# A change to a kernel

A Trainium2 kernel in Tile. Each change is traced through the code before it is run; then its result is given, and at the end why.

## The inputs

From the reference program:

~~~python
kernel_name = 'mk_sandwich_d2_jaxref_r8_7ec8b8'
~~~

The reference program's inputs, by name, type and shape:

~~~text
L0_attn_x: float32 [16, 256, 128]
L0_attn_in_proj_w: float32 [128, 512]
L0_attn_conv_w: float32 [256, 4]
L0_attn_conv_b: float32 [256]
L0_attn_x_proj_w: float32 [256, 40]
L0_attn_dt_proj_w: float32 [8, 256]
L0_attn_dt_proj_b: float32 [256]
L0_attn_A_log: float32 [256, 16]
L0_attn_D_param: float32 [256]
L0_attn_out_proj_w: float32 [256, 128]
L0_ffn_wq: float32 [128, 128]
L0_ffn_bq: float32 [128]
L0_ffn_wk: float32 [128, 128]
L0_ffn_bk: float32 [128]
L0_ffn_wv: float32 [128, 128]
L0_ffn_bv: float32 [128]
L0_ffn_wo: float32 [128, 128]
L0_ffn_bo: float32 [128]
L0_ffn_ln1_g: float32 [128]
L0_ffn_ln1_b: float32 [128]
L0_ffn_ln2_g: float32 [128]
L0_ffn_ln2_b: float32 [128]
L0_ffn_wr: float32 [128, 8]
L0_ffn_w1: float32 [8, 128, 512]
L0_ffn_b1: float32 [8, 512]
L0_ffn_w2: float32 [8, 512, 128]
L0_ffn_b2: float32 [8, 128]
L1_attn_W_qkv: float32 [128, 384]
L1_attn_b_qkv: float32 [384]
L1_attn_W_out: float32 [128, 128]
L1_attn_b_out: float32 [128]
L1_ffn_wqkv: float32 [2, 128, 1536]
L1_ffn_q_scale: float32 [2, 64]
L1_ffn_k_scale: float32 [2, 64]
L1_ffn_wo: float32 [2, 512, 128]
L1_ffn_ln_g: float32 [2, 128]
L1_ffn_ln_b: float32 [2, 128]
L1_ffn_w1: float32 [2, 128, 682]
L1_ffn_b1: float32 [2, 682]
L1_ffn_w2: float32 [2, 341, 128]
L1_ffn_b2: float32 [2, 128]
~~~

## The kernel

This version passes the check below. Parts that the changes do not touch are left out, as marked.

~~~python
from contextlib import ExitStack
import numpy as np
import concourse.bass as bass
import concourse.tile as tile
from concourse import mybir
from concourse._compat import with_exitstack
F32 = mybir.dt.float32
F32R = mybir.dt.float32r
BF16 = mybir.dt.bfloat16
I32 = mybir.dt.int32
AF = mybir.ActivationFunctionType
ALU = mybir.AluOpType
AX = mybir.AxisListType
PSUM = bass.MemoryType.PSUM
EPS = 1e-5
def host_constants():
    c = {}
    p = np.arange(128)
    sel8 = np.zeros((128, 8, 128), np.float32)
    for gi in range(8):
        for col in range(128):
            sel8[:, gi, col] = ((p % 64) // 8 == gi) & ((p % 8) == col // 16)
# ... lines 23 to 28 left out
    c["c_iota8"] = np.tile(np.arange(8, dtype=np.float32), (128, 1))
# ... lines 30 to 32 left out
    c["c_off2"] = np.tile(np.array([[1, -1], [0, 1023]], np.float32), (128, 1, 1))
# ... lines 34 to 49 left out
    def ok(qi):
        win = qi // 64
        return (k <= qi) & (qi <= k + 64) & (k // 64 <= win) & (k // 64 >= win - 1)
# ... lines 53 to 68 left out
    rt = np.tile(rot.reshape(256, 2, 2, 64).transpose(3, 1, 2, 0), (2, 1, 1, 1))
# ... lines 70 to 78 left out
def sandwich_kernel(ctx, tc, t, stages=(1, 2, 3, 4, 5), NU=8):
    nc = tc.nc
    V, A, G, T, S = nc.vector, nc.scalar, nc.gpsimd, nc.tensor, nc.sync
    C = 1024
    per = ctx.enter_context(tc.tile_pool(name="per", bufs=1))
    dram = ctx.enter_context(tc.tile_pool(name="dram", bufs=1, space=bass.MemoryType.DRAM))
    def ldc(pool, name, shape, src, eng=None):
        x = pool.tile(shape, F32, tag=name, name=name)
        (eng or S).dma_start(x, src)
        return x
    def column(pool, name, src):
        return ldc(pool, name, [128, 1], src.rearrange("(p o) -> p o", o=1))
    A.preload_act_table_set("natural_log_exp_and_others")
    X = per.tile([128, 32, 128], F32, tag="X", name="X")
# ... lines 93 to 96 left out
    LG = per.tile([128, 32, 8], F32, tag="LG", name="LG")
    IX = per.tile([128, 32, 2], F32, tag="IX", name="IX")
    LC = per.tile([128, 32, 2], F32, tag="LC", name="LC")
    MX = per.tile([128, 32, 2], F32, tag="MX", name="MX")
    iot = ldc(per, "iot", [128, 8], t["c_iota8"])
    cnt16 = per.tile([128, 16], F32, tag="cnt16", name="cnt16")
    V.memset(cnt16, 0.0)
    x2d = dram.tile([128, 32, 128], F32, tag="x2d", name="x2d")
    bufs = [dram.tile([8 * C, 128], F32, tag=f"buf{j}", name=f"buf{j}") for j in range(2)]
    ybuf = dram.tile([8 * C, 128], F32, tag="ybuf", name="ybuf")
    scat = []
    def rsqrt_eps(pool, var, n, tag, clip=False, shape=None):
        ve = pool.tile([128, n], F32, tag=tag + "ve", name=tag + "ve")
        if clip:
            vv = ve.rearrange("p (a b c d) -> p a b c d", b=shape[1], c=shape[2], d=shape[3]) if shape else ve
            V.tensor_scalar(vv, var, 1e-24, None, ALU.max)
        else:
            V.tensor_scalar(ve, var, EPS, None, ALU.add)
        y = pool.tile([128, n], F32, tag=tag + "y", name=tag + "y")
        A.activation(y, ve, AF.Ln)
        A.activation(y, y, AF.Exp, scale=-0.5)
        q = pool.tile([128, n], F32, tag=tag + "q", name=tag + "q")
        V.tensor_tensor(q, y, y, ALU.mult)
        V.scalar_tensor_tensor(q, q, -0.5, ve, ALU.mult, ALU.mult)
        r = pool.tile([128, n], F32, tag=tag + "r", name=tag + "r")
        V.scalar_tensor_tensor(r, q, 1.5, y, ALU.add, ALU.mult)
        return r
    def row_stats(pool, srcs, tag):
        n = len(srcs)
        st = pool.tile([128, n, 6], F32, tag=tag + "st", name=tag + "st")
        mv = pool.tile([128, n, 2], F32, tag=tag + "mv", name=tag + "mv")
        for i, s in enumerate(srcs):
            V.bn_stats(st[:, i, :], s)
            V.bn_aggr(mv[:, i, :], st[:, i, :])
        return mv
    def scale_shift(pool, mv, r, n, tag):
        s = pool.tile([128, n], F32, tag=tag + "ss", name=tag + "ss")
        V.scalar_tensor_tensor(s, mv[:, :, 0], -1.0, r, ALU.mult, ALU.mult)
        return s
    def ln_coeffs(pool, srcs, tag):
        mv = row_stats(pool, srcs, tag)
        r = rsqrt_eps(pool, mv[:, :, 1], len(srcs), tag)
        return r, scale_shift(pool, mv, r, len(srcs), tag), mv
    def g_affine(out, in_, scale, shift):
        G.tensor_scalar(out, in_, scale, shift, ALU.mult, ALU.add)
    def transposes(dst, srcs):
        for i, s in enumerate(srcs):
            T.transpose(dst[:, 128 * i:128 * i + 128], s, ident)
    def pipeline(parts):
        steps = sorted(((a + (b - a) * i / n, k) for k, (a, b, n, _) in enumerate(parts) for i in range(n)))
        for _, k in steps:
            next(parts[k][3], None)
        for p in parts:
            assert next(p[3], "end") == "end"
    def phase1():
        with ExitStack() as pc:
            w = pc.enter_context(tc.tile_pool(name="mw", bufs=1))
            psg = pc.enter_context(tc.tile_pool(name="psg", bufs=2, space=PSUM))
            psy = pc.enter_context(tc.tile_pool(name="psy", bufs=1, space=PSUM))
            psm = pc.enter_context(tc.tile_pool(name="psm", bufs=1, space=PSUM))
            pss = pc.enter_context(tc.tile_pool(name="pss", bufs=2, space=PSUM))
            psa = pc.enter_context(tc.tile_pool(name="psa", bufs=2, space=PSUM))
            def ld(name, shape, src, eng=None):
                return ldc(w, name, shape, src, eng)
            def wt(name, shape, dt=F32):
                return w.tile(shape, dt, tag=name, name=name)
            setup = tc.tile_pool(name="mset", bufs=1)
            sp = setup.__enter__()
            inw = ldc(sp, "inw", [128, 512], t["L0_attn_in_proj_w"], A)
            cwb = ldc(sp, "cwb", [128, 256, 4], t["L0_attn_conv_w"].rearrange("d k -> (d k)").partition_broadcast(128), A)
            convb = ld("convb", [128, 2], t["L0_attn_conv_b"].rearrange("(c p) -> p c", p=128))
            xpw = ld("xpw", [128, 2, 40], t["L0_attn_x_proj_w"].rearrange("(c p) k -> p c k", p=128), A)
            dtw = ldc(sp, "dtw", [128, 256], t["c_zero"])
            for r0 in (0, 64):
                S.dma_start(dtw[r0:r0 + 8, :], t["L0_attn_dt_proj_w"])
            dtb = ld("dtb", [128, 2], t["L0_attn_dt_proj_b"].rearrange("(c p) -> p c", p=128))
            Dp = ld("Dp", [128, 2], t["L0_attn_D_param"].rearrange("(c p) -> p c", p=128))
            alog = ldc(sp, "alog", [32, 128], t["L0_attn_A_log"].rearrange("(g l) n -> g (l n)", l=8))
            outw = ld("outw", [128, 2, 128], t["L0_attn_out_proj_w"].rearrange("(c p) m -> p c m", p=128))
            selT = ld("selT", [128, 4, 32], t["c_selT"])
            sel8f = ldc(sp, "sel8f", [128, 8, 128], t["c_sel8"], A)
            sel8 = wt("sel8", [128, 8, 128], F32R)
            V.tensor_copy(sel8, sel8f)
            wc = sp.tile([128, 4, 256], F32, tag="wc", name="wc")
            for k in range(4):
                V.tensor_tensor(wc[:, k, :], inw[:, 0:256], cwb[:, :, k], ALU.mult)
            def split(name, shape, src):
                hi, lo = wt(name + "h", shape, F32R), wt(name + "l", shape, F32R)
                A.copy(hi, src)
                V.tensor_tensor(lo, src, hi, ALU.subtract)
                return hi, lo
            wcs = split("wc", [128, 4, 256], wc)
            wzs = split("wz", [128, 256], inw[:, 256:512])
            dtws = split("dtw", [128, 256], dtw)
            selBf = ldc(sp, "selBf", [128, 2, 128], t["c_selB"])
            selB = wt("selB", [128, 2, 128], F32R)
            V.tensor_copy(selB, selBf)
            zf = ldc(sp, "zf", [128, 256], t["c_zero"])
            pjs = []
            for i in range(2):
                d = wt(f"pj{i}", [128, 512], F32R)
                for q in range(2):
                    V.tensor_copy(d[:, 256 * q:256 * q + 256], zf)
                pjs.append(d)
            pa = psm.tile([128, 512], F32, tag="m", name="pa")
            T.transpose(pa[:, 0:32], alog, ident[0:32, 0:32])
            aneg = wt("aneg", [128, 32])
            A.activation(aneg, pa[:, 0:32], AF.Exp)
            V.tensor_scalar(aneg, aneg, -1.0, None, ALU.mult)
            das = []
            for i in range(3):
                d = wt(f"da{i}", [128, 2, 256])
                G.memset(d, 0.0)
                das.append(d)
            xT, xL = (wt(nm, [128, 2, 259], F32R) for nm in ("xT", "xL"))
            for d in (xT, xL):
                V.tensor_copy(d[:, :, 0:3], zf[:, 0:6].rearrange("p (b t) -> p b t", b=2))
            aw = {nm: ld("aw" + nm, [128, 128], t["L0_ffn_w" + nm], A) for nm in "qkvo"}
            l1g, l1b = column(w, "l1g", t["L0_ffn_ln1_g"]), column(w, "l1b", t["L0_ffn_ln1_b"])
            l2g, l2b = column(w, "l2g", t["L0_ffn_ln2_g"]), column(w, "l2b", t["L0_ffn_ln2_b"])
            bcol = {nm: column(w, "ab" + nm, t["L0_ffn_b" + nm]) for nm in "qkv"}
            bo_bc = ld("bo_bc", [128, 128], t["L0_ffn_bo"].partition_broadcast(128))
            wr = ld("wr", [128, 8], t["L0_ffn_wr"])
            SC = 8 ** -0.5
            pb = psm.tile([128, 512], F32, tag="m", name="pb")
            for i, nm in enumerate("qkv"):
                T.matmul(pb[:, i:i + 1], aw[nm], l1b, start=True, stop=True)
            for i, nm in enumerate("qkv"):
                V.tensor_tensor(bcol[nm], bcol[nm], pb[:, i:i + 1], ALU.add)
            V.tensor_scalar(bcol["q"], bcol["q"], SC, None, ALU.mult)
            V.tensor_scalar(aw["q"], aw["q"], l1g, SC, ALU.mult, ALU.mult)
            V.tensor_scalar(aw["k"], aw["k"], l1g, None, ALU.mult)
            V.tensor_scalar(aw["v"], aw["v"], l1g, None, ALU.mult)
            onesf = wt("onesf", [128, 128])
            V.memset(onesf, 1.0)
            bvx, l2x = sp.tile([128, 128], F32, tag="bvx", name="bvx"), sp.tile([128, 128], F32, tag="l2x", name="l2x")
            V.tensor_scalar(bvx, onesf, bcol["v"], None, ALU.mult)
            V.tensor_scalar(l2x, onesf, l2b, None, ALU.mult)
            pb2 = psa.tile([128, 512], F32, tag="a", name="pb2")
            T.matmul(pb2[:, 0:128], bvx, aw["o"], start=True, stop=True)
            T.matmul(pb2[:, 128:136], l2x, wr, start=True, stop=True)
            V.tensor_tensor(bo_bc, bo_bc, pb2[:, 0:128], ALU.add)
            br_bc = wt("br_bc", [128, 8])
            V.tensor_copy(br_bc, pb2[:, 128:136])
            V.tensor_scalar(wr, wr, l2g, None, ALU.mult)
            Qzs, K4s = [], []
            for i in range(5):
                d = wt(f"QK{i}", [128, 4, 4, 256] if i < 2 else [128, 4, 256])
                G.memset(d, 0.0)
                (Qzs if i < 2 else K4s).append(d)
            e2 = wt("e2", [32, 16], F32R)
            V.tensor_copy(e2, ldc(sp, "e2f", [32, 16], t["c_e2"]))
            VXs = []
            for i in range(3):
                vx = wt(f"VX{i}", [128, 2, 16, 32])
                G.memset(vx, 0.0)
                G.memset(vx[:, :, :, 8:9], 1.0)
                VXs.append(vx)
            tri = ld("tri", [128, 128], t["c_tri"])
            sc0 = ld("sc0", [128, 16, 5], t["c_scan0"])
            off2 = ld("off2", [128, 2, 2], t["c_off2"])
            zt = wt("zt", [128, 1, 128])
            G.memset(zt, 0.0)
            for b in bufs:
                for q in range(8):
                    S.dma_start(b[C * q:C * q + C, :].rearrange("(p i) d -> p i d", p=128), zt.to_broadcast([128, 8, 128]))
            setup.__exit__(None, None, None)
            fk = pc.enter_context(tc.tile_pool(name="fk", bufs=2))
            ak = pc.enter_context(tc.tile_pool(name="ak", bufs=2))
            sm = pc.enter_context(tc.tile_pool(name="sm", bufs=2))
            nda = [0]
            def ft(name, shape=None, dt=F32, bufs=3):
                return fk.tile(shape or [128, 512], dt, tag="ftmp" if dt == F32 else "ftmpr", bufs=bufs, name=name)
            fronts = {}
            def front(u):
# ... lines 272 to 276 left out
                pT = psm.tile([128, 512], F32, tag="m", name="pT")
# ... lines 278 to 282 left out
                xz = fk.tile([128, 4, 512], F32, tag="xz", name="xz")
                for c in range(4):
                    px = psm.tile([128, 2, 256], F32, tag="m", name="px")
                    cs = slice(128 * (c % 2), 128 * (c % 2) + 128)
                    taps = [(wcs, k, slice(k, k + 256)) for k in range(4)] if c < 2 else [(wzs, None, slice(3, 259))]
                    mms = []
                    for (wh, wl), k, ts in taps:
                        wh, wl = (x[:, cs] if k is None else x[:, k, cs] for x in (wh, wl))
                        mms += [(wh, xT[:, :, ts]), (wh, xL[:, :, ts]), (wl, xT[:, :, ts])]
                    for n, (a, b) in enumerate(mms):
                        T.matmul(px, a, b, start=(n == 0), stop=(n == len(mms) - 1))
                    if c < 2:
                        A.activation(xz[:, c, :], px.rearrange("p b t -> p (b t)"), AF.Identity, bias=convb[:, c:c + 1])
                    else:
                        A.copy(xz[:, c, :], px.rearrange("p b t -> p (b t)"))
                    yield
                A.activation(xz, xz, AF.Silu)
                tc.keep_in_program_order(A.preload_act_table_set("natural_log_exp_and_others"))
                pd = psm.tile([128, 512], F32, tag="m", name="pd")
# ... lines 302 to 308 left out
                for i, nm in enumerate("BC"):
                    pb = psm.tile([128, 512], F32, tag="m", name="pb" + nm)
                    T.matmul(pb, selB[:, i, :], pj, start=True, stop=True)
                    rp = fk.tile([128, 512], F32, tag="rep" + nm, name="rep" + nm)
                    A.copy(rp, pb)
                    rep.append(rp)
                    yield
                stk = {}
                for dc in range(2):
                    pe = psm.tile([128, 512], F32, tag="m", name="pe")
                    for n, x in enumerate(dtws):
                        T.matmul(pe, x[:, 128 * dc:128 * dc + 128], pj, start=(n == 0), stop=(n == 1))
                    b = dtb[:, dc:dc + 1]
# ... lines 322 to 329 left out
                    for nm, src in (("t", dt), ("u", du)):
                        for h in range(2):
                            k = fk.tile([128, 512], F32R, tag=f"st{nm}{h}", bufs=2, name=f"st{nm}{h}")
                            r0 = slice(64 * h, 64 * h + 64)
                            A.copy(k[64 * h:64 * h + 64], src[r0])
                            if h == 0:
                                V.tensor_tensor(k[64:128], src[r0], k[0:64], ALU.subtract)
                            else:
                                V.tensor_tensor(k[0:64], src[r0], k[64:128], ALU.subtract)
                            stk[nm, dc, h] = k
                        yield
                fronts[u] = xz, rep, stk
            def loop(u):
                xz, rep, stk = fronts.pop(u)
                Xu = X[:, 4 * u:4 * u + 4, :]
                yg = fk.tile([128, 2, 512], F32, tag="yg", bufs=1, name="yg")
                for dc in range(2):
                    py = psy.tile([128, 512], F32, tag="y", name="py")
                    for j in range(4):
                        hcs = []
                        for ct in range(4):
                            gl = ct * 4 + j
                            g, half, gi = dc * 16 + gl, gl // 8, gl % 8
                            p1 = psg.tile([128, 2, 256], F32, tag="g", name="p1")
# ... lines 354 to 357 left out
                            p2 = psg.tile([128, 512], F32, tag="g", name="p2")
                            T.matmul(p2, sel8[:, gi, :], stk["u", dc, half], start=True, stop=True)
                            hh = fk.tile([128, 512], F32, tag="h", bufs=5, name="hh")
                            V.tensor_tensor(hh, p2, rep[0], ALU.mult)
                            V.tensor_tensor_scan(hh, da.rearrange("p b t -> p (b t)"), hh, 0.0, ALU.mult, ALU.add)
                            G.tensor_tensor(hh, hh, rep[1], ALU.mult)
                            hcs.append(hh)
                            yield
                        for ct in range(4):
# ... lines 367 to 369 left out
                po = psy.tile([128, 4, 128], F32, tag="y", name="po")
# ... lines 371 to 374 left out
                lno = fk.tile([128, 4, 128], F32, tag="h", bufs=5, name="lno")
# ... lines 376 to 378 left out
            def at(name, shape=None, tag=None, dt=F32, bufs=2):
                return ak.tile(shape or [128, 256], dt, tag=tag or name, bufs=bufs, name=name)
            def pa(name, shape):
                return psa.tile(shape, F32, tag="a", name=name)
            heads = {}
            def attn_qkv(b):
                Qz, K4 = Qzs[b % 2], K4s[b % 3]
                Xb = X[:, 2 * b:2 * b + 2, :]
                r, s, mv = ln_coeffs(sm, [Xb[:, i, :] for i in range(2)], "c")
                v2 = sm.tile([128, 2], F32, tag="v2", name="v2")
                V.tensor_tensor(v2, mv[:, :, 1], r, ALU.mult)
                V.tensor_tensor(v2, v2, r, ALU.mult)
                r1 = rsqrt_eps(sm, v2, 2, "d")
                rr = sm.tile([128, 2, 2], F32, tag="rr", name="rr")
                V.tensor_tensor(rr[:, 0, :], r, r1, ALU.mult)
                V.tensor_tensor(rr[:, 1, :], s, r1, ALU.mult)
                rs = sm.tile([128, 2, 2], F32, tag="rs1", bufs=5, name="rs1")
                V.tensor_copy(rs[:, 0, :], r)
                V.tensor_copy(rs[:, 1, :], s)
                hn = at("hn", [128, 2, 128], "atmp")
                for i in range(2):
                    A.activation(hn[:, i, :], Xb[:, i, :], AF.Identity, scale=rr[:, 0, i:i + 1], bias=rr[:, 1, i:i + 1])
                ph = pa("ph", [128, 256])
                transposes(ph, [hn[:, i, :] for i in range(2)])
                hT = at("hT", None, "atmp")
                A.copy(hT, ph)
                yield
                VX = VXs[b % 3]
                pq = pa("pq", [128, 2, 256])
                for i, nm in enumerate("qk"):
                    T.matmul(pq[:, i, :], aw[nm], hT, start=True, stop=True)
                hi = at("hi", [128, 2, 256], "qhi", F32R, 1)
                lo = at("lo", [128, 2, 256], "qlo", F32R, 1)
                for i, nm in enumerate("qk"):
                    A.activation(hi[:, i, :], pq[:, i, :], AF.Identity, bias=bcol[nm])
                for i, nm in enumerate("qk"):
                    V.scalar_tensor_tensor(lo[:, i, :], pq[:, i, :], bcol[nm], hi[:, i, :], ALU.add, ALU.subtract)
                yield
                for i, nm in enumerate("qk"):
                    sd = dram.tile([16, 3, 8, 256], F32, tag="sd" + nm, bufs=2, name="sd" + nm)
                    for j, x in enumerate((hi, lo, hi) if i == 0 else (hi, hi, lo)):
                        S.dma_start(sd[:, j], x[:, i, :].bitcast(F32))
                    for r_ in range(4):
                        rows = slice(32 * r_, 32 * r_ + 24)
                        S.dma_start(Qz[rows, r_] if i == 0 else K4[rows], sd.rearrange("(g r) j d t -> r (j d) g t", r=4)[r_])
                    yield
                pv = pa("pv", [128, 2, 128])
                for i in range(2):
                    T.matmul(pv[:, i, :], hT[:, 128 * i:128 * i + 128], aw["v"], start=True, stop=True)
                A.copy(VX[:, :, :, 0:8], pv.rearrange("p i (h d) -> p i h d", h=16))
                heads[b] = Qz.bitcast(F32R), K4.bitcast(F32R), rs
            def attn_max(b):
                Qz, K4, rs = heads[b]
                nmx = sm.tile([128, 2, 4, 4], F32, tag="nmx", name="nmx")
                for i in range(2):
                    for r_ in range(4):
                        for g in (0, 2):
                            pS = pss.tile([128, 2, 256], F32, tag="s", name="pS")
                            for k in range(2):
                                T.matmul(pS[:, k, :], Qz[:, r_, g + k, 128 * i:128 * i + 128], K4[:, g + k, :], start=True, stop=True)
                            V.tensor_reduce(nmx[:, i, g:g + 2, r_], pS, AX.X, ALU.max, negate=True)
                            yield
                nm2 = sm.tile([128, 2, 16, 2], F32R, tag="nm2", name="nm2")
                nmf = nmx.rearrange("p i g r -> p i (g r)")
                V.tensor_copy(nm2[:, :, :, 0], nmf)
                V.tensor_tensor(nm2[:, :, :, 1], nmf, nm2[:, :, :, 0], ALU.subtract)
                pm = pa("pm", [32, 256])
                transposes(pm, [nm2[:, i].rearrange("p h j -> p (h j)").bitcast(F32) for i in range(2)])
                mT = at("mT", [32, 256], "mT", F32R)
                A.copy(mT, pm)
                heads[b] = Qz, K4, rs, mT
            def attn_out(b, H2s):
                ho = 2 * (b % 2)
                if ho == 0:
                    H2s[b // 2] = ak.tile([128, 4, 128], F32, tag="H2", name="H2")
                H2 = H2s[b // 2]
                Qz, K4, rs, mT = heads.pop(b)
                VX = VXs[b % 3]
                ogs = [at("og", [128, 2, 256]) for _ in range(2)]
                for g in range(4):
                    po = pa("po", [128, 256])
                    es = []
                    for r_ in range(4):
                        pS = pss.tile([128, 2, 256], F32, tag="s", name="pST")
                        for kt in range(2):
                            T.matmul(pS[:, kt, :], K4[:, g, 128 * kt:128 * kt + 128], Qz[:, r_, g, :], start=True, stop=False)
                            h = 4 * g + r_
                            T.matmul(pS[:, kt, :], e2[:, h:h + 1].to_broadcast([32, 128]), mT, start=False, stop=True)
                        e = ak.tile([128, 2, 256], F32, tag="E", bufs=5, name="E")
                        A.activation(e, pS, AF.Exp)
                        es.append(e)
                        yield
                    for kt in range(2):
                        for r_ in range(4):
                            T.matmul(po[32 * r_:32 * r_ + 32, :], VX[:, kt, 4 * g + r_, :], es[r_][:, kt, :], start=(kt == 0), stop=(kt == 1))
                    A.copy(ogs[g // 2][:, g % 2, :], po)
                    yield
                o = at("o", [128, 2, 16, 8], "otmp")
                for i in range(2):
                    pt = pa("pt", [128, 16, 32])
                    for g in range(4):
                        T.transpose(pt[:, 4 * g:4 * g + 4, :].rearrange("p r k -> p (r k)"), ogs[g // 2][:, g % 2, 128 * i:128 * i + 128], ident)
                    rc = sm.tile([128, 16], F32, tag="rc", name="rc")
                    V.reciprocal(rc, pt[:, :, 8])
                    V.tensor_tensor(o[:, i], pt[:, :, 0:8], rc[:, :, None].to_broadcast([128, 16, 8]), ALU.mult)
                pt2 = pa("pt2", [128, 256])
                transposes(pt2, [o[:, i].rearrange("p h d -> p (h d)") for i in range(2)])
                oT = at("oT", None, "otmp")
                A.copy(oT, pt2)
                yield
                xnb = at("xnb", [128, 2, 128], bufs=1)
                for i in range(2):
                    g_affine(xnb[:, i, :], X[:, 2 * b + i, :], rs[:, 0, i:i + 1], rs[:, 1, i:i + 1])
                G.tensor_tensor(xnb, xnb, bo_bc[:, None, :].to_broadcast([128, 2, 128]), ALU.add)
                pw = pa("pw", [128, 2, 128])
                for i in range(2):
                    T.matmul(pw[:, i, :], oT[:, 128 * i:128 * i + 128], aw["o"], start=True, stop=True)
                X2 = at("X2", [128, 2, 128], "otmp")
                V.tensor_tensor(X2, pw, xnb, ALU.add)
                S.dma_start(x2d[:, 2 * b:2 * b + 2, :], X2)
                yield
                r, s, _ = ln_coeffs(sm, [X2[:, i, :] for i in range(2)], "e")
                for i in range(2):
                    g_affine(H2[:, ho + i, :], X2[:, i, :], r[:, i:i + 1], s[:, i:i + 1])
                p3 = pa("p3", [128, 256])
                transposes(p3, [H2[:, ho + i, :] for i in range(2)])
                h2T = at("h2T", None, "otmp")
                A.copy(h2T, p3)
                pl = pa("pl", [128, 2, 8])
                for i in range(2):
                    T.matmul(pl[:, i, :], h2T[:, 128 * i:128 * i + 128], wr, start=True, stop=True)
                V.tensor_tensor(LG[:, 2 * b:2 * b + 2, :], pl, br_bc[:, None, :].to_broadcast([128, 2, 8]), ALU.add)
            def route(u, H2s):
                H2 = H2s.pop(u)
                us = slice(4 * u, 4 * u + 4)
                io = iot[:, None, :].to_broadcast([128, 4, 8])
                oh = sm.tile([128, 4, 2, 8], F32, tag="oh", name="oh")
                lg = LG[:, us, :]
                for j in range(2):
                    mx, ix = MX[:, us, j], IX[:, us, j]
                    V.tensor_reduce(mx, lg, AX.X, ALU.max)
                    q = sm.tile([128, 4, 8], F32, tag="rq", name="rq")
                    V.tensor_tensor(q, lg, mx[:, :, None].to_broadcast([128, 4, 8]), ALU.is_equal)
                    V.scalar_tensor_tensor(q, q, -8.0, io, ALU.mult, ALU.add)
                    V.tensor_reduce(ix, q, AX.X, ALU.min)
                    V.tensor_tensor(oh[:, :, j, :], q, ix[:, :, None].to_broadcast([128, 4, 8]), ALU.is_equal)
                    if j == 0:
                        lg = sm.tile([128, 4, 8], F32, tag="lg2", name="lg2")
                        V.scalar_tensor_tensor(lg, oh[:, :, 0, :], -3e38, LG[:, us, :], ALU.mult, ALU.add)
                ixs, lcs = IX[:, us, :], LC[:, us, :]
                V.tensor_scalar(ixs, ixs, 8.0, None, ALU.add)
                ohf = oh.rearrange("p i j e -> p (i j e)")
                pp = psa.tile([128, 2, 4, 16], F32, tag="a", name="pp")
                T.matmul(pp[:, 0].rearrange("p i e -> p (i e)"), tri, ohf, start=True, stop=True)
                T.matmul(pp[:, 1].rearrange("p i e -> p (i e)"), onesf, ohf, start=True, stop=True)
                arr = sm.tile([128, 16, 5], F32, tag="arr", name="arr")
                V.tensor_copy(arr[:, :, 0], cnt16)
                V.tensor_copy(arr[:, :, 1:5], pp[:, 1].rearrange("p i e -> p e i"))
                inc = sm.tile([128, 16, 5], F32, tag="inc", name="inc")
                V.tensor_tensor_scan(inc.rearrange("p e i -> p (e i)"), sc0.rearrange("p e i -> p (e i)"), arr.rearrange("p e i -> p (e i)"), 0.0, ALU.mult, ALU.add)
                V.tensor_copy(cnt16, inc[:, :, 4])
                loc = sm.tile([128, 4, 16], F32, tag="loc", name="loc")
                V.tensor_tensor(loc, pp[:, 0], inc[:, :, 0:4].rearrange("p e i -> p i e"), ALU.add)
                V.tensor_tensor(loc, loc, oh.rearrange("p i j e -> p i (j e)"), ALU.mult)
                V.tensor_reduce(lcs, loc.rearrange("p i (j e) -> p i j e", j=2), AX.X, ALU.add)
                v = sm.tile([128, 4, 2], F32, tag="rv", name="rv")
                V.tensor_scalar(v, lcs, float(C), -65536.0, ALU.is_lt, ALU.mult)
                sl = sm.tile([128, 4, 2], F32, tag="rs", name="rs")
                V.tensor_tensor(sl, lcs, off2[:, 0:1, :].to_broadcast([128, 4, 2]), ALU.mult)
                V.tensor_tensor(sl, sl, off2[:, 1:2, :].to_broadcast([128, 4, 2]), ALU.add)
                V.scalar_tensor_tensor(sl, ixs, float(C), sl, ALU.mult, ALU.add)
                si = sm.tile([128, 4, 2], I32, tag="si", bufs=3, name="si")
                V.scalar_tensor_tensor(si, v, 65536.0, sl, ALU.add, ALU.add)
                for i in range(4):
                    for j in range(2):
                        ins = G.indirect_dma_start(bufs[j][:], bass.IndirectOffsetOnAxis(ap=si[:, i, j:j + 1], axis=0), H2[:, i, :], None, bounds_check=8 * C - 1, oob_is_err=False)
                        for k in scat:
                            tc.declare_no_dep(ins.ins, k.ins, reason="distinct rows")
                        scat.append(ins)
                yield
            parts, H2 = [], {}
            AT = 3.01
            for u in range(NU):
                if 1 in stages:
                    parts.append((2 * u + -2, 2 * u + 0, 14, front(u)))
                    parts.append((2 * u, 2 * u + 2, 34, loop(u)))
                if 2 in stages:
                    for b in (2 * u, 2 * u + 1):
                        at_ = b + AT
                        parts.append((at_ + -1, at_ + -1 + 0.6, 5, attn_qkv(b)))
                        parts.append((at_ + -0.4, at_ + -0.4 + 0.6, 18, attn_max(b)))
                        parts.append((at_ + 0.2, at_ + 0.2 + 0.8, 25, attn_out(b, H2)))
                    parts.append((at_ + 0.2 + 0.8 + 0.1, at_ + 0.2 + 0.8 + 0.2, 2, route(u, H2)))
            pipeline(parts)
    def phase2():
        with ExitStack() as pc:
            w = pc.enter_context(tc.tile_pool(name="ew", bufs=1))
            wk = pc.enter_context(tc.tile_pool(name="ek", bufs=2))
            sm = pc.enter_context(tc.tile_pool(name="es", bufs=1))
            psm = pc.enter_context(tc.tile_pool(name="epsm", bufs=4, space=PSUM))
            psh = pc.enter_context(tc.tile_pool(name="epsh", bufs=4, space=PSUM))
            def s3(name, shape=None, dt=F32):
                return sm.tile(shape or [128, 32, 8], dt, tag=name, name=name)
            w1f = ldc(w, "w1f", [128, 8, 512], t["L0_ffn_w1"].rearrange("e c f -> c e f"), A)
            w2f = ldc(w, "w2f", [128, 8, 4, 128], t["L0_ffn_w2"].rearrange("e (k p) d -> p e k d", p=128), A)
            b1r = ldc(w, "b1r", [32, 128], t["L0_ffn_b1"].rearrange("e (k p) -> (e k) p", p=128))
            b2b = ldc(w, "b2b", [128, 8, 128], t["L0_ffn_b2"].rearrange("e d -> (e d)").partition_broadcast(128))
            g2c, b2c = column(w, "g2c", t["L0_ffn_ln2_g"]), column(w, "b2c", t["L0_ffn_ln2_b"])
            b1c = w.tile([128, 8, 4], F32, tag="b1c", name="b1c")
            sid = ldc(w, "sid", [128, 8], t["c_slot"])
            pb = psm.tile([128, 512], F32, tag="m", name="pb1")
            T.transpose(pb[:, 0:32], b1r, ident[0:32, 0:32])
            V.tensor_copy(b1c, pb[:, 0:32].rearrange("p (e k) -> p e k", e=8))
            pb2 = psm.tile([128, 512], F32, tag="m", name="pb2")
# ... lines 593 to 596 left out
            w1h = w.tile([128, 8, 512], F32R, tag="w1h", name="w1h")
            w1l = w.tile([128, 8, 512], F32R, tag="w1l", name="w1l")
# ... lines 599 to 602 left out
            m2 = s3("m2", [128, 8, 8])
            V.tensor_tensor(m2, sid[:, None, :].to_broadcast([128, 8, 8]), n1[:, :, None].to_broadcast([128, 8, 8]), ALU.is_ge)
            ybs = []
            for e in range(8):
                be = []
                for j in range(2):
                    b = wk.tile([128, 8, 128], F32, tag=f"be{j}", name=f"be{j}")
                    d = S.dma_start(b, bufs[j][C * e:C * e + C, :].rearrange("(i p) d -> p i d", p=128))
                    for k in scat:
                        tc.add_manual_dep(d.ins, k.ins.name, mybir.DependencyInfo(mybir.DependencyClass.Sync, mybir.DependencyReason.DATA), reason="rows are in place")
                    be.append(b)
                for i in range(8):
                    V.scalar_tensor_tensor(be[0][:, i, :], be[1][:, i, :], m2[:, e, i:i + 1], be[0][:, i, :], ALU.mult, ALU.add)
                ye = wk.tile([128, 8, 128], F32, tag="ye", name="ye")
                for hf in range(2):
                    pt = psm.tile([128, 512], F32, tag="m", name="pt")
                    transposes(pt, [be[0][:, 4 * hf + i, :] for i in range(4)])
                    xh = wk.tile([128, 512], F32R, tag="xh", name="xh")
                    xl = wk.tile([128, 512], F32R, tag="xl", name="xl")
# ... lines 622 to 624 left out
                    for k in range(4):
                        ph = psh.tile([128, 512], F32, tag="h", name="ph")
                        sl = slice(128 * k, 128 * k + 128)
                        T.matmul(ph, w1h[:, e, sl], xh, start=True, stop=False)
                        T.matmul(ph, w1h[:, e, sl], xl, start=False, stop=False)
                        T.matmul(ph, w1l[:, e, sl], xh, start=False, stop=True)
                        h = wk.tile([128, 512], F32, tag=f"hh{k}", name=f"hh{k}")
                        if k % 2:
                            V.tensor_scalar(h, ph, b1c[:, e, k:k + 1], 0.0, ALU.add, ALU.max)
                        else:
                            A.activation(h, ph, AF.Relu, bias=b1c[:, e, k:k + 1])
                        hs.append(h)
                    py = psm.tile([128, 4, 128], F32, tag="m", name="py")
                    for i in range(4):
                        for k in range(4):
                            T.matmul(py[:, i, :], hs[k][:, 128 * i:128 * i + 128], w2f[:, e, k, :], start=(k == 0), stop=(k == 3))
                    V.tensor_tensor(ye[:, 4 * hf:4 * hf + 4, :], py, b2b[:, e:e + 1, :].to_broadcast([128, 4, 128]), ALU.add)
                S.dma_start(ybuf[C * e:C * e + C, :].rearrange("(i p) d -> p i d", p=128), ye)
            def bc8(x):
                return x[:, :, None].to_broadcast([128, 32, 8])
            mx1, mx2 = MX[:, :, 0], MX[:, :, 1]
            l1, l2 = LC[:, :, 0], LC[:, :, 1]
# ... lines 647 to 656 left out
            q = s3("q")
            V.tensor_tensor(q, iot[:, None, :].to_broadcast([128, 32, 8]), bc8(IX[:, :, 1]), ALU.is_equal)
            V.tensor_tensor(q, q, n1[:, None, :].to_broadcast([128, 32, 8]), ALU.mult)
            nn = s3("nn", [128, 32])
            V.tensor_reduce(nn, q, AX.X, ALU.add)
# ... lines 662 to 676 left out
            for u in range(NU):
                x2 = wk.tile([128, 4, 128], F32, tag="x2", name="x2")
                S.dma_start(x2, x2d[:, 4 * u:4 * u + 4, :])
                for i in range(4):
                    ti = 4 * u + i
                    for j, p in enumerate((p1, p2)):
                        y = wk.tile([128, 128], F32, tag="yy", bufs=8, name="yy")
# ... lines 684 to 690 left out
    def phase3():
        with ExitStack() as pc:
            w = pc.enter_context(tc.tile_pool(name="lw", bufs=1))
            psq = pc.enter_context(tc.tile_pool(name="lpq", bufs=2, space=PSUM))
            pss = pc.enter_context(tc.tile_pool(name="lps", bufs=3, space=PSUM))
            pso = pc.enter_context(tc.tile_pool(name="lpo", bufs=1, space=PSUM))
            psf = pc.enter_context(tc.tile_pool(name="lpf", bufs=2, space=PSUM))
            SC = 8 ** -0.5
            setup = tc.tile_pool(name="lset", bufs=1)
            sp = setup.__enter__()
            cw = ldc(w, "cw", [128, 384], t["L1_attn_W_qkv"])
            cbqk = ldc(w, "cbqk", [128, 256], t["L1_attn_b_qkv"][0:256].partition_broadcast(128))
            cbv = column(w, "cbv", t["L1_attn_b_qkv"][256:384])
            cwo = w.tile([128, 4, 4, 128], F32, tag="cwo", name="cwo")
# ... lines 705 to 715 left out
            selR = w.tile([16, 4, 128], F32R, tag="selR", name="selR")
            V.tensor_copy(selR, selRf)
            Ysh = []
            for i in range(2):
                d = w.tile([128, 4, 128], F32, tag=f"Ysh{i}", name=f"Ysh{i}")
                V.memset(d, 0.0)
                Ysh.append(d)
            ge = w.tile([128, 3, 512], F32, tag="ge", name="ge")
            V.memset(ge[:, 2, :], 0.0)
            def split(name, shape, src):
                hi = w.tile(shape, F32R, tag=name + "h", name=name + "h")
                lo = w.tile(shape, F32R, tag=name + "l", name=name + "l")
                A.copy(hi, src)
                V.tensor_tensor(lo, src, hi, ALU.subtract)
                return hi, lo
            L = []
            for l in range(2):
# ... lines 733 to 737 left out
                b1 = w.tile([128, 6], F32, tag=f"b1{l}", name=f"b1{l}")
                pb = psf.tile([128, 512], F32, tag="f", name="pb")
# ... lines 740 to 752 left out
                w2 = w.tile([128, 3, 128], F32, tag=f"w2{l}", name=f"w2{l}")
# ... lines 754 to 757 left out
                tabs = w.tile([128, 2, 2, 256], F32, tag=f"tab{l}", name=f"tab{l}")
                qs = sp.tile([128, 2, 2], F32, tag="qs", name="qs")
# ... lines 760 to 770 left out
            wk = pc.enter_context(tc.tile_pool(name="lk", bufs=1))
            sm = pc.enter_context(tc.tile_pool(name="ls", bufs=2))
            def sb(name, shape=None, tag=None, dt=F32, bufs=1):
                return wk.tile(shape or [128, 4, 128], dt, tag=tag or name, bufs=bufs, name=name)
            def st(name, shape, dt=F32):
                return sm.tile(shape, dt, tag=name, name=name)
            def pf(name, shape):
                return psf.tile(shape, F32, tag="f", name=name)
            def pq(name, shape):
                return psq.tile(shape, F32, tag="q", name=name)
            def norm4(dst, src, tag):
                r, s, _ = ln_coeffs(sm, [src[:, i, :] for i in range(4)], tag)
                for i in range(4):
                    g_affine(dst[:, i, :], src[:, i, :], r[:, i:i + 1], s[:, i:i + 1])
            Ys, QK, OT = {}, {}, {}
            def attn1(u):
# ... lines 787 to 851 left out
                yd = dram.tile([512, 128], F32, tag="yd", bufs=2, name="yd")
# ... lines 853 to 858 left out
            def begin(u):
                Y = Ys[u] = sb("Y", bufs=4)
                norm4(Y, X[:, 4 * u:4 * u + 4, :], "i")
                yield
            def finish(u):
                Y, Xu = Ys.pop(u), X[:, 4 * u:4 * u + 4, :]
                norm4(Y, Y, "j")
                G.tensor_tensor(Xu, Xu, Y, ALU.add)
                yield
            def shifted(ysh, Y):
                S.dma_start(ysh[:, :, 0:64], Y[:, :, 0:64])
                S.dma_start(ysh[1:128, :, 64:128], Y[0:127, :, 64:128])
                S.dma_start(ysh[0:1, 1::2, 64:128], Y[127:128, 0::2, 64:128])
            def hilo(src, n, pool, tag):
                pt = pool("pth", [128, 128 * n])
                transposes(pt, [src[:, i, :] for i in range(n)])
                hi, lo = (sb(x, [128, 128 * n], x + tag, F32R) for x in ("hi", "lo"))
                A.copy(hi, pt)
                V.tensor_tensor(lo, pt, hi, ALU.subtract)
                return hi, lo
            def mm3(out, lh, rh):
                T.matmul(out, lh[0], rh[0], start=True, stop=False)
                T.matmul(out, lh[0], rh[1], start=False, stop=False)
                T.matmul(out, lh[1], rh[0], start=False, stop=True)
# ... lines 883 to 890 left out
                def get(c):
                    pR = pf("pR", [128, 2, 256])
                    for k in range(2):
                        T.matmul(pR[:, k, :], selR[:, 2 * c + k, :], rT, start=True, stop=True)
                    return pR
                return get
            def qkv(b, l):
# ... lines 898 to 901 left out
                rq = sm.tile([128, 2, 8], F32, tag="rq", bufs=3, name="rq")
# ... lines 903 to 951 left out
            def inner(b, l):
# ... lines 953 to 957 left out
                for n in range(5):
                    if n < 4:
                        pp = [pss.tile([128, 2, 128], F32, tag="s", name="ps") for _ in range(2)]
# ... lines 961 to 967 left out
                        E = got[n] = sb("E", [128, 2, 2, 128], bufs=3)
# ... lines 969 to 972 left out
                    if n > 0:
                        c = n - 1
                        E = got.pop(c)
                        pt = pss.tile([128, 2, 2, 128], F32, tag="s", name="pte")
# ... lines 977 to 979 left out
                        if c % 2 == 0:
                            po = pso.tile([128, 2, 256], F32, tag="o", name="po")
# ... lines 982 to 1059 left out
_INS = [
# ... lines 1061 to 1068 left out
def kernel(**inputs):
    import concourse.bacc as bacc
    from concourse.bass_utils import run_bass_kernel_spmd
    nc = bacc.Bacc("TRN2", target_bir_lowering=False, num_devices=1)
    arrays = {n: np.ascontiguousarray(inputs[n]) for n in _INS}
    arrays.update(host_constants())
    aps = {n: nc.dram_tensor(n, a.shape, mybir.dt.from_np(a.dtype), kind="ExternalInput").ap() for n, a in arrays.items()}
    aps["out"] = nc.dram_tensor("out", (16, 256, 128), F32, kind="ExternalOutput").ap()
    with tile.TileContext(nc, schedule_with_timeline_sim=True) as tc:
        sandwich_kernel(tc, aps)
    r = run_bass_kernel_spmd(nc, [arrays], core_ids=[0])
    return r.results[0]["out"]
~~~

## The check

Each version is built for the chip and then run in the instruction-level simulator with its race detector on. The run must end, and the outputs must be finite and agree with the reference within bounds. A version can fail by a data race, a semaphore race, a deadlock, NaN or inf, wrong values, a read of memory that it has not written, or a refusal by the build. The simulator fills memory that was never written with NaN and refuses most reads of bytes that still belong to an earlier tile. Tile gives a tile its slot at its first write; tiles of one tag take their slots in the order in which the code first writes them, while other ready work may be reordered; a deadlock over slots is found when the kernel is built.

## Change 1, to the kernel above

~~~diff
--- before.py
+++ after.py
@@ -239,13 +239,13 @@
             br_bc = wt("br_bc", [128, 8])
             V.tensor_copy(br_bc, pb2[:, 128:136])
             V.tensor_scalar(wr, wr, l2g, None, ALU.mult)
-            Qzs, K4s = [], []
-            for i in range(5):
-                d = wt(f"QK{i}", [128, 4, 4, 256] if i < 2 else [128, 4, 256])
+            Kzs, sdq = [], []
+            for i in range(2):
+                d = wt(f"Kz{i}", [128, 4, 4, 256])
                 G.memset(d, 0.0)
-                (Qzs if i < 2 else K4s).append(d)
-            e2 = wt("e2", [32, 16], F32R)
-            V.tensor_copy(e2, ldc(sp, "e2f", [32, 16], t["c_e2"]))
+                for r_ in range(4):
+                    G.memset(d[32 * r_:32 * r_ + 32, :, r_, :], 1.0)
+                Kzs.append(d)
             VXs = []
             for i in range(3):
                 vx = wt(f"VX{i}", [128, 2, 16, 32])
@@ -257,6 +257,10 @@
             off2 = ld("off2", [128, 2, 2], t["c_off2"])
             zt = wt("zt", [128, 1, 128])
             G.memset(zt, 0.0)
+            for i in range(2):
+                d = dram.tile([16, 32, 256], F32, tag=f"sdq{i}", name=f"sdq{i}")
+                S.dma_start(d[:, 24:32, :].rearrange("h p (a c) -> h (p a) c", a=2), zt[0:16].to_broadcast([16, 16, 128]))
+                sdq.append(d)
             for b in bufs:
                 for q in range(8):
                     S.dma_start(b[C * q:C * q + C, :].rearrange("(p i) d -> p i d", p=128), zt.to_broadcast([128, 8, 128]))
@@ -382,7 +386,7 @@
                 return psa.tile(shape, F32, tag="a", name=name)
             heads = {}
             def attn_qkv(b):
-                Qz, K4 = Qzs[b % 2], K4s[b % 3]
+                Kz, sd = Kzs[b % 2], sdq[b % 2]
                 Xb = X[:, 2 * b:2 * b + 2, :]
                 r, s, mv = ln_coeffs(sm, [Xb[:, i, :] for i in range(2)], "c")
                 v2 = sm.tile([128, 2], F32, tag="v2", name="v2")
@@ -405,37 +409,41 @@
                 yield
                 VX = VXs[b % 3]
                 pq = pa("pq", [128, 2, 256])
+                hi = at("hi", [128, 2, 256], "qhi", F32R, 1)
+                lo = at("lo", [128, 2, 256], "qlo", F32R, 1)
                 for i, nm in enumerate("qk"):
                     T.matmul(pq[:, i, :], aw[nm], hT, start=True, stop=True)
-                hi = at("hi", [128, 2, 256], "qhi", F32R, 1)
-                lo = at("lo", [128, 2, 256], "qlo", F32R, 1)
                 for i, nm in enumerate("qk"):
                     A.activation(hi[:, i, :], pq[:, i, :], AF.Identity, bias=bcol[nm])
                 for i, nm in enumerate("qk"):
                     V.scalar_tensor_tensor(lo[:, i, :], pq[:, i, :], bcol[nm], hi[:, i, :], ALU.add, ALU.subtract)
                 yield
-                for i, nm in enumerate("qk"):
-                    sd = dram.tile([16, 3, 8, 256], F32, tag="sd" + nm, bufs=2, name="sd" + nm)
-                    for j, x in enumerate((hi, lo, hi) if i == 0 else (hi, hi, lo)):
-                        S.dma_start(sd[:, j], x[:, i, :].bitcast(F32))
-                    for r_ in range(4):
-                        rows = slice(32 * r_, 32 * r_ + 24)
-                        S.dma_start(Qz[rows, r_] if i == 0 else K4[rows], sd.rearrange("(g r) j d t -> r (j d) g t", r=4)[r_])
-                    yield
+                for j, x in enumerate((hi, lo, hi)):
+                    S.dma_start(sd[:, 8 * j:8 * j + 8], x[:, 0, :].bitcast(F32))
+                Q4 = at("Q4", [128, 4, 256], "Q4", F32, 2)
+                S.dma_start(Q4, sd.rearrange("(g r) p t -> (r p) g t", r=4))
+                yield
+                sk = dram.tile([16, 3, 8, 256], F32, tag="sdk", bufs=2, name="sdk")
+                for j, x in enumerate((hi, hi, lo)):
+                    S.dma_start(sk[:, j], x[:, 1, :].bitcast(F32))
+                for r_ in range(4):
+                    S.dma_start(Kz[32 * r_:32 * r_ + 24, :, r_, :], sk.rearrange("(g r) j d t -> r (j d) g t", r=4)[r_])
+                yield
                 pv = pa("pv", [128, 2, 128])
                 for i in range(2):
                     T.matmul(pv[:, i, :], hT[:, 128 * i:128 * i + 128], aw["v"], start=True, stop=True)
                 A.copy(VX[:, :, :, 0:8], pv.rearrange("p i (h d) -> p i h d", h=16))
-                heads[b] = Qz.bitcast(F32R), K4.bitcast(F32R), rs
+                heads[b] = Q4, Kz.bitcast(F32R), rs
             def attn_max(b):
-                Qz, K4, rs = heads[b]
+                Q4, Kz, rs = heads[b]
+                Q4r = Q4.bitcast(F32R)
                 nmx = sm.tile([128, 2, 4, 4], F32, tag="nmx", name="nmx")
                 for i in range(2):
                     for r_ in range(4):
                         for g in (0, 2):
                             pS = pss.tile([128, 2, 256], F32, tag="s", name="pS")
                             for k in range(2):
-                                T.matmul(pS[:, k, :], Qz[:, r_, g + k, 128 * i:128 * i + 128], K4[:, g + k, :], start=True, stop=True)
+                                T.matmul(pS[:, k, :], Q4r[:, g + k, 128 * i:128 * i + 128], Kz[:, g + k, r_, :], start=True, stop=True)
                             V.tensor_reduce(nmx[:, i, g:g + 2, r_], pS, AX.X, ALU.max, negate=True)
                             yield
                 nm2 = sm.tile([128, 2, 16, 2], F32R, tag="nm2", name="nm2")
@@ -444,15 +452,19 @@
                 V.tensor_tensor(nm2[:, :, :, 1], nmf, nm2[:, :, :, 0], ALU.subtract)
                 pm = pa("pm", [32, 256])
                 transposes(pm, [nm2[:, i].rearrange("p h j -> p (h j)").bitcast(F32) for i in range(2)])
-                mT = at("mT", [32, 256], "mT", F32R)
+                mT = at("mT", [32, 256], "atmp")
                 A.copy(mT, pm)
-                heads[b] = Qz, K4, rs, mT
+                md = dram.tile([16, 2, 256], F32, tag="md", bufs=2, name="md")
+                S.dma_start(md.rearrange("h j t -> (h j) t"), mT)
+                for r_ in range(4):
+                    S.dma_start(Q4[32 * r_ + 24:32 * r_ + 26], md.rearrange("(g r) j t -> r j g t", r=4)[r_])
             def attn_out(b, H2s):
                 ho = 2 * (b % 2)
                 if ho == 0:
                     H2s[b // 2] = ak.tile([128, 4, 128], F32, tag="H2", name="H2")
                 H2 = H2s[b // 2]
-                Qz, K4, rs, mT = heads.pop(b)
+                Q4, Kz, rs = heads.pop(b)
+                Q4r = Q4.bitcast(F32R)
                 VX = VXs[b % 3]
                 ogs = [at("og", [128, 2, 256]) for _ in range(2)]
                 for g in range(4):
@@ -461,9 +473,7 @@
                     for r_ in range(4):
                         pS = pss.tile([128, 2, 256], F32, tag="s", name="pST")
                         for kt in range(2):
-                            T.matmul(pS[:, kt, :], K4[:, g, 128 * kt:128 * kt + 128], Qz[:, r_, g, :], start=True, stop=False)
-                            h = 4 * g + r_
-                            T.matmul(pS[:, kt, :], e2[:, h:h + 1].to_broadcast([32, 128]), mT, start=False, stop=True)
+                            T.matmul(pS[:, kt, :], Kz[:, g, r_, 128 * kt:128 * kt + 128], Q4r[:, g, :], start=True, stop=True)
                         e = ak.tile([128, 2, 256], F32, tag="E", bufs=5, name="E")
                         A.activation(e, pS, AF.Exp)
                         es.append(e)
@@ -565,10 +575,10 @@
                 if 2 in stages:
                     for b in (2 * u, 2 * u + 1):
                         at_ = b + AT
-                        parts.append((at_ + -1, at_ + -1 + 0.6, 5, attn_qkv(b)))
-                        parts.append((at_ + -0.4, at_ + -0.4 + 0.6, 18, attn_max(b)))
-                        parts.append((at_ + 0.2, at_ + 0.2 + 0.8, 25, attn_out(b, H2)))
-                    parts.append((at_ + 0.2 + 0.8 + 0.1, at_ + 0.2 + 0.8 + 0.2, 2, route(u, H2)))
+                        parts.append((at_ + -1, at_ + -1 + 1, 5, attn_qkv(b)))
+                        parts.append((at_ + 0, at_ + 0 + 1, 18, attn_max(b)))
+                        parts.append((at_ + 1.2, at_ + 1.2 + 1.1, 25, attn_out(b, H2)))
+                    parts.append((at_ + 1.2 + 1.2, at_ + 1.2 + 1.3, 2, route(u, H2)))
             pipeline(parts)
     def phase2():
         with ExitStack() as pc:
~~~

### Trace

1. The hunks, in order.
- Setup: `Qzs`, `K4s` and `e2` go. Two persistent `Kz{i}` tiles `[128, 4, 4, 256]` come, indexed (g, r_), zeroed, with ones on rows 32r_ to 32r_+31 at index r_.
- Setup: two DRAM tiles `sdq{i}` `[16, 32, 256]`, with rows 24:32 filled from `zt`.
- `attn_qkv`: takes `Kzs[b % 2], sdq[b % 2]`. The `hi`/`lo` tile calls move up. Q goes through `sd` into a rotating `Q4` (tag "Q4", bufs 2). K goes through `sk` (tag "sdk", bufs 2) into `Kz`.
- `attn_max`: operands become `Q4r` and `Kz`. `mT` moves to tag "atmp" as F32, then goes through `md` into `Q4` rows 32r+24 and 32r+25.
- `attn_out`: one matmul per kt replaces two.
- Schedule: qkv covers at_-1 to at_, max at_ to at_+1, out at_+1.2 to at_+2.3, route at_+2.4 to at_+2.5.

2. Does the algebra survive? `Kz[:, g, r_, :]` is zero outside row group r_. Inside it, 24 rows hold (hi, hi, lo) of K and rows 24 to 31 hold 1.0. `Q4` holds (hi, lo, hi), then zeros. In `attn_max` the ones meet zeros and the scores are unchanged. Afterwards rows 24 and 25 of each group hold the two halves of the negated maximum, which the ones add to the score. This is the job `e2` and `mT` had. The formula holds.

3. Are shapes and initial bytes in order? `sd.rearrange("(g r) p t -> (r p) g t", r=4)`: the r stride is 32*256 = 8192 and p has 32 steps of 256, so (r p) merges into 128 partitions. Rows 0:24 come from three DMAs of 8 rows and rows 24:32 from the `zt` DMA, so all 32 are written before `Q4` reads them. `d[:, 24:32, :]` viewed as (p a) by c is `[16, 16, 128]`, matching `zt[0:16].to_broadcast`. Memsets start at partitions 0, 32, 64 and 96, in SBUF, which GpSimd can write. No fault here.

4. Space: removed are 2*16 KiB + 3*4 KiB = 44 KiB of `QK` per partition; added are 32 KiB of `Kz` and 2*4 KiB of `Q4`, 40 KiB. The total shrinks, so no sum is needed.

5. Can the "atmp" slots (bufs 2) jam? Take attn_max(b) with a = b + 3.01. The same span holds attn_qkv(b+1), whose five steps fall at a+0, 0.2, 0.4, 0.6 and 0.8. First writes are hn(b+1), hT(b+1) at a+0, then mT(b) at a+16/18 = a+0.889. mT takes hn's slot, whose last reader is the transpose at a+0. hn(b+2) at a+1.0 takes hT(b+1)'s slot, last read by `pv` at a+0.8. Every release precedes its claim in the code.

6. `VXs[b % 3]`: written at a-0.2, read by attn_out(b) from a+1.2 to below a+2.3, rewritten by attn_qkv(b+3) at a+2.8. Three buffers cover the later schedule.

7. `Kzs[b % 2]`: does every read for block b come before the rewrite by block b+2? attn_qkv(b+2) starts at a+1.0 and steps by 0.2. Its step 0 ends at the yield after `A.copy(hT, ph)`, step 1 after `lo`, step 2 after `Q4`, and step 3 holds `S.dma_start(Kz[32 * r_:32 * r_ + 24, :, r_, :], ...)`. Step 3 falls at a+1.6.
attn_out(b) has steps at a+1.2+0.044*i. Each g takes five yields: four for r_, one after the copy of `po`. So g=0 scores are i=0..3, g=1 are 5..8 (up to a+1.552), g=2 are 10..13 (a+1.64 to a+1.772), g=3 are 15..18 (a+1.86 to a+1.992).
The writes at a+1.6 therefore stand in the traced code before the g=2 and g=3 score matmuls of block b.

8. The same in numbers: for b=0, a=3.01. attn_qkv(2) writes `Kzs[0]` at 4.61; attn_out(0) issues g=2 from 4.65. For b=7, attn_qkv(9) writes `Kzs[1]` at 11.61; attn_out(7) g=2 starts at 11.65. For b=13, attn_qkv(15) writes at 17.61 against 17.65. Blocks 14 and 15 have no successor and escape.

9. Could tracking save the older contents? `Kz` is one persistent tile, not a rotation, so accesses are ordered as traced. The DMA waits for the earlier reads (attn_max(b), g=0 and g=1), and the g=2, g=3 matmuls wait for the DMA as a true dependency. This is ordered, not a race, but the data are K of block b+2. In the old schedule attn_out(b) was over by a+1.0 and K had three copies, so there was no such overlap.

10. Does `Q4` turn this into a deadlock? Q4(b+2) is first written at a+1.4, but its slot is Q4(b)'s, still read until a+1.992. Its DMA must wait for those matmuls. They wait for the Kz(b+2) DMAs, which need only `sk`, hence `hi` and `lo`; none needs Q4(b+2). Ready work can be moved past the waiting DMA, so the Kz DMAs can go ahead on SP. A cycle would need them held behind the waiting DMA.

11. Do PSUM slots close a cycle instead? attn_max(b+2) first writes tag "s" at a+2.0, after the last score of attn_out(b) at a+1.992. On tag "a", pv(b+2) at a+1.8 needs `hT` and `aw["v"]`, not Q4(b+2). Neither tag puts a tile depending on Q4(b+2) ahead of what frees Q4(b). The same positions recur for every b.

12. What do the bad scores do? For heads with g=2 and 3, exp receives q(b)·k(b+2) minus the maximum of q(b)·k(b). Values come from normalised rows and should stay finite, but attention weights mix keys of another block with values `VXs[b % 3]` of block b. Half the heads of 14 of 16 blocks are wrong, reaching X2, the routing logits and the output.

13. Weighing: the reuse of `Kz` at a+1.6 under reads at a+1.64 to a+1.992 is fixed by the traced order and holds on every schedule. A deadlock through `Q4` is a lesser possibility, depending on the scheduler's handling of a waiting DMA. Overflow in exp is less likely. The forecast is finite but wrong values.

Verdict before the run: it gives wrong values (chance of passing: 4 in 100).

### Result

The version produced NaN or inf.

~~~text
NonfiniteError: dt.float32@pST_2012_set:[[512, 128], [1, 512]]_acted has 41 nonfinite elements, 0.06256103515625%
~~~

## Trying a fix

Steps 7 to 9 found it. `pST_2012` carries `attn_out` scores into `AF.Exp`; 41 of its 128*512 results are nonfinite, the overflow step 12 doubted. The repair must trace every score before step 3's `Kz` rewrite; moving `attn_out` earlier costs no third 16 KiB copy.

~~~diff
--- before.py
+++ after.py
@@ -578,6 +578,6 @@
                         parts.append((at_ + -1, at_ + -1 + 1, 5, attn_qkv(b)))
                         parts.append((at_ + 0, at_ + 0 + 1, 18, attn_max(b)))
-                        parts.append((at_ + 1.2, at_ + 1.2 + 1.1, 25, attn_out(b, H2)))
-                    parts.append((at_ + 1.2 + 1.2, at_ + 1.2 + 1.3, 2, route(u, H2)))
+                        parts.append((at_ + 0.9, at_ + 0.9 + 0.65, 25, attn_out(b, H2)))
+                    parts.append((at_ + 0.9 + 0.7, at_ + 0.9 + 0.8, 2, route(u, H2)))
             pipeline(parts)
     def phase2():
~~~

`attn_out` starts at a+0.9, after `attn_max` ends at a+0.889. Its last score falls at a+0.9+0.026*18 = a+1.368, before `Q4` is reclaimed at a+1.4 and `Kz` rewritten at a+1.6. It finishes at a+1.472, before routing at a+1.6. No storage is added. The remaining risks are a slot wait around the `md` round trip and a numerical fault hidden by the wrong keys; neither shows in the printed lines. Chance of passing: 86 in 100.

The patched version passed the check.

The pass bears out the order of `Kz` reads and rewrites as the cause (the patched version was not run on a chip). It cures the fault and keeps both `Kz` copies and the merged matmul. It gives up most of the gap between `attn_max` and `attn_out`, now a+0.889 to a+0.9 in traced order, around the `md` round trip. A third `Kz` copy is another place to mend, if 16 KiB more per partition fits.

## Why change 1 failed

Tile keeps traced order on a persistent tile, so a read placed after a rewrite gets the new bytes and no race is reported. The subtracted maximum bounds the exponent at about zero only while both come from the same keys; past about 88, `AF.Exp` overflows fp32. The message shows nonfinite results and not the scores; that the exponentials overflowed is inferred from the lost bound. Before the change, `attn_out` ended before the next rewrite began. A chip would be harmed (not run): the program itself feeds the wrong keys.

The trace in hindsight. Steps 7 to 9 reached the cause, and their times recount correctly. Step 12 went wrong: "Values come from normalised rows and should stay finite". It assumed without checking that a normalised input bounds the scores. The rows pass through `aw["q"]` and `aw["k"]`, whose values are not shown, and step 12 itself says that the subtracted maximum belongs to other keys.

Eight such tiles per block over 14 blocks make 112 tiles of 65536 exponents, so the extreme score decides, not the typical one. Step 13's "Overflow in exp is less likely" repeats the error, and its forecast of finite values and the verdict rest on it. Printed lines showed that the guard against overflow was gone; the input magnitudes that decide whether it overflows are not printed.

The possible deadlock through `Q4`, which step 13 kept open, did not occur: the failing version built and ran as far as the exponentials. In the patched version the last score read of `Q4` stands before the next claim of its slot.

To carry over. When a change cuts the copies of a persistent operand, moves its reader later or moves its rewrite earlier, compare the last read with the next rewrite in traced order. If a softmax's scores and its subtracted maximum can then come from different data, count exp overflow as a first outcome, since the maximum no longer bounds the exponent.
